# A change to a kernel

A Trainium2 kernel in raw Bass. Each change is traced through the code before it is run; then its result is given, and at the end why.

## The inputs

From the reference program:

~~~python
kernel_name = 'mk_conv_preact_d2_conv_nchw256_r2_dc9fe8'
~~~

The reference program's inputs, by name, type and shape:

~~~text
x: float32 [2, 128, 128, 128]
L0_conv_Wa: float32 [128, 128]
L0_conv_ba: float32 [128]
L0_conv_Wb: float32 [128, 128]
L0_conv_bb: float32 [128]
L0_conv_Wg: float32 [128, 128]
L0_conv_bg: float32 [128]
L0_conv_Wo: float32 [128, 128]
L0_conv_bo: float32 [128]
L1_conv_w_off: float32 [18, 128, 3, 3]
L1_conv_b_off: float32 [18]
L1_conv_w_def: float32 [128, 128, 3, 3]
~~~

## The kernel

This version passes the check below. Parts that the changes do not touch are left out, as marked.

~~~python
from contextlib import ExitStack
import concourse.bass as bass
from concourse import mybir
IMGS, CH, HH, WW = 2, 128, 128, 128
P = 128
GC = 4
GROUPS = IMGS * CH // GC
GPI = CH // GC
FG = GC * WW
TAPS, NOFF = 9, 18
REACH = 2
MARGIN = REACH + 1
BR, WC, UW = 8, 4, 64
HR = BR // 2
RPI, SIDES = HH // BR, WW // UW
BPI = RPI * SIDES
BANDS = IMGS * BPI
CENTERS = UW + 2
CW = CENTERS * HR
WINDOWS = -(-CENTERS // WC)
STEPS = WINDOWS - 1
WIN = WC * HR
SRC_R, SRC_C = BR + 2 * MARGIN, WC + 2 * REACH
NEAR_R = HR + 2 * REACH
COPIES = 2
WPIX = SRC_R * SRC_C
# ... lines 27 to 33 left out
BW = BR * UW
# ... lines 35 to 43 left out
F16 = mybir.dt.float16
# ... lines 45 to 49 left out
RAW_AT = 96
CONST_AT = RAW_AT + NOFF
BIAS_AT = CONST_AT + 2 + RAMPS
BIAS_PARTS = 3
SUM_ROWS = BIAS_AT + BIAS_PARTS
TROWS = 3
HALF = BW // 2
# ... lines 57 to 63 stand in the diff
W_STEPS = 16
FINAL_STEPS = 14
KROWS = CONE + CROWS
AXIS_ROWS = 32
OWN = 3 * TAPS
PIXEL_SCALE, WEIGHT_TOP = 128.0, 8192.0
DEF, OFF = 0, 1
def wait(eng, sem, n):
    if isinstance(n, int) and n <= 0:
        return
    eng.wait_ge(sem, n)
# ... lines 75 to 83 left out
def preact_conv_kernel(nc, x, Wa, ba, Wb, bb, Wg, bg, Wo, bo, w_off, b_off, w_def,
                       ident_d, group_mask_d, select_d, select_all_d, coords_d, out):
    with ExitStack() as ctx:
        def sb(name, shape, dt=F32):
            return ctx.enter_context(nc.sbuf_tensor(name, shape, dt))
        def sem(name):
            return ctx.enter_context(nc.semaphore(name))
# ... lines 91 to 95 left out
        pairs = [ctx.enter_context(nc.psum_tensor(f"pair{i}", [P, 2, 512], F32)) for i in range(2)]
        bank = [pairs[0][:, 0], pairs[0][:, 1], pairs[1][:, 0], pairs[1][:, 1]]
        bank += [ctx.enter_context(nc.psum_tensor(f"bank{i}", [P, 512], F32))[:]
                 for i in range(4, 8)]
        XR, BATCH = 8, 4
# ... lines 101 to 108 left out
        w_abg_hi, w_abg_lo = (abg_space[:, 3 * (i + 2) * P // 2:3 * (i + 3) * P // 2].bitcast(F16)
# ... lines 110 to 118 left out
        w_hi, w_lo = (sb(n, [P, TAPS, P], F16) for n in ("w_hi", "w_lo"))
        woff = sb("woff", [P, TAPS, 2 * 32], F16)
# ... lines 121 to 123 left out
        w_top_all, w_scale, unscale = (sb(n, [P, 2]) for n in ("w_top_all", "w_scale", "unscale"))
        select = sb("select", [SUM_ROWS, 2, P], F16)
        BR2 = XR // BATCH
        XA = 6
        weights = sb("weights", [P, 2, 2 * TAPS, CW])
        xg = (weights[:, 1].rearrange("p k c -> p (k c)")[:, 0:XR * FG]
# ... lines 130 to 137 left out
        ramps = z[:, 0].rearrange("p w r c -> p (w r c)")[:, 0:BW // 2].bitcast(BF16)
        samples_hi, samples_lo = (sb(n, [P, 2, 2 * TAPS, CW], F16)
# ... lines 140 to 152 left out
        s6 = sb("s6", [P, BATCH, 6])
# ... lines 154 to 163 left out
        norm_band = sb("norm_band", [P, 2, IMGS, BPI])
        raw = sb("raw", [P, RING * RB, PADC])
        far_raw = raw[:, 0:SRC_R, :].rearrange("p r w -> p (r w)")
# ... lines 167 to 175 stand in the diff
        zT_flat = zT[:, TAPS:].rearrange("p w c -> p (w c)")
        w_offs = zT_flat[:, 0:TAPS * NOFF].rearrange("p (k c) -> p k c", k=TAPS)
        select_all = (zT_flat[:, 2 * P:(2 + TAPS) * P].bitcast(BF16)
                      .rearrange("p (j c) -> p j c", j=NOFF))
        chosen = (zT_flat[:, (2 + TAPS) * P:(3 + TAPS) * P].bitcast(BF16)
                  .rearrange("p (h c) -> p h c", h=2))
        w_work = [weights[:, 0].rearrange("p k c -> p (k c)")[:, 0:TAPS * P],
                  weights[:, 0].rearrange("p k c -> p (k c)")[:, TAPS * P:TAPS * (P + NOFF)]]
# ... lines 184 to 187 left out
        w_his, w_los = ([both[0][:], both[1][:, :, 0:NOFF]]
# ... lines 189 to 192 left out
        bias_parts = (y[0:1, 1, :].bitcast(F16)[:, 0:BIAS_PARTS * 2 * P]
                      .rearrange("p (i c) -> p i c", i=BIAS_PARTS))
        far_band = sb("far_band", [BANDS, 1])
        far_any = sb("far_any", [1, 1])
        flags = sb("flags", [1, BANDS], I32)
# ... lines 198 to 201 left out
        middle = ramps[0:NOFF]
        parts = sb("parts", [P, BW], BF16)
        offs, rest = hy_far[0:NOFF, 0], hy_far[0:NOFF, 1]
        row_in, row_z, row_zT = (hy_far[:, 2, i * P:(i + 1) * P] for i in range(3))
        far_dist, far_hats = hx_far[:, 0:2], hx_far[:, 2:4]
        samples, far_weights = (weights[:, i].rearrange("p k c -> p (k c)")[:, 0:TAPS * BW]
# ... lines 208 to 218 left out
        select_set = sem("select_set")
# ... lines 220 to 255 left out
        final = sem("final")
        raw_in = [sem(f"raw_in{s}") for s in range(RING)]
        z_ready = sem("z_ready")
        z_near_ready = sem("z_near_ready")
# ... lines 260 to 265 stand in the diff
        dist_ready = sem("dist_ready")
        reached = sem("reached")
        hat_out = [sem(f"hat_out{s}") for s in range(AHEAD)]
        hat_in = [sem(f"hat_in{i}") for i in range(PIECES)]
# ... lines 270 to 275 stand in the diff
        sampled = sem("sampled")
        samples_ready = sem("samples_ready")
        lows_ready = sem("lows_ready")
        scaling = sem("scaling")
# ... lines 280 to 293 left out
        g_weights_ready, g_added, g_y_ready = (
            sem(f"g_{n}") for n in ("weights_ready", "added", "y_ready"))
# ... lines 296 to 327 left out
        B_T, B_A, B_B, B_G, B_AB, B_O, B_ST, B_W = range(8)
        B_OFF, B_CONV, B_ZT, B_S = 0, 2, 3, (4, 5, 6, 7)
# ... lines 330 to 336 left out
        def sampled_step(n, p):
            first, end = step_columns(p)
            return (bank[B_S[(STEPS * n + p) % len(B_S)]][:, 0:2 * TAPS * (end - first)]
                    .rearrange("p (k c) -> p k c", k=2 * TAPS))
# ... lines 341 to 347 stand in the diff
        def first_block(n):
            return n // BPI * BLOCKS + n % BPI // SIDES * (BR // RB)
        def last_unit(block):
            b = min(block % BLOCKS // (BR // RB), RPI - 1)
            return block // BLOCKS * BPI + b * SIDES + SIDES - 1
        def block_landed(block):
# ... lines 354 to 360 stand in the diff
                    if kind in stages and 0 <= m < BANDS:
                        stages[kind](m, m % 2, j)
        block = ctx.enter_context(nc.Block())
        @block.sync
        def _(sp):
# ... lines 366 to 384 left out
            sp.dma_start(bias_off[0:NOFF, :],
# ... lines 386 to 389 left out
            sp.wait_ge(select_set, 2)
            sp.dma_start(ramps[CONST_AT:CONST_AT + 1, :], coords_d[0:1]).then_inc(in_select, 16)
            def load_ramp(row, of, columns, source):
                for h in range(2):
                    sp.dma_start(
                        ramps[row:row + 1, :].rearrange("p (w h r) -> p h w r", h=2, r=HR)
                        [:, h, columns],
                        coords_d[of:of + 1, :].rearrange("p (w h r) -> p w h r", h=2, r=HR)
                        [:, source, h],
                        allow_slow_non_contiguous=True).then_inc(in_select, 16)
            for i in range(BIAS_PARTS):
                sp.dma_start(ramps[BIAS_AT + i:BIAS_AT + i + 1, :],
                             coords_d[0:1]).then_inc(in_select, 16)
            load_ramp(CONST_AT + 1, 1, slice(0, UW), slice(0, UW))
            load_ramp(CONST_AT + 2, 2, slice(0, UW), slice(0, UW))
            for kx in range(1, RAMPS):
                load_ramp(CONST_AT + 2 + kx, 2, slice(0, UW - kx), slice(kx, UW))
                load_ramp(CONST_AT + 2 + kx, 2, slice(UW - kx, UW), slice(UW % WC, UW % WC + kx))
            own = (select_d.rearrange("p (g k) (c r) -> p g c r k", g=TROWS, r=SRC_R))
            sp.dma_start(chosen[CONST_AT + 1:CONST_AT + 2, 0, 0:SRC_R * TAPS],
                         coords_d[0:1, 0:SRC_R * TAPS]).then_inc(in_select, 16)
            for g in range(TROWS):
                at = g * TROWS * SRC_R
                sp.dma_start(
                    chosen[CONST_AT:CONST_AT + 1, 0, at:at + TROWS * SRC_R]
# ... lines 415 to 418 left out
            for kx in range(TROWS):
                row = CONST_AT + 2 + kx
                sp.dma_start(across[row:row + 1, :, kx:kx + 1],
                             coords_d[0:1, 0:SRC_C * TROWS].rearrange("p (c k) -> p c k", k=1),
                             allow_slow_non_contiguous=True).then_inc(in_select, 16)
            for k in range(TAPS):
                sp.dma_start(
                    chosen[CONST_AT:CONST_AT + 1, 1, 0:SRC_C * TAPS]
# ... lines 427 to 430 left out
            sp.dma_start(bias_row[:, P + RAW_AT:P + CONST_AT],
# ... lines 432 to 439 left out
            def store_x1(g, s):
                wait(sp, x1_ready, g + 1)
                sp.dma_start(x1_groups[bass.ds(g, 1), MARGIN:MARGIN + HH]
                             .rearrange("g r f w -> (g r) f w"),
# ... lines 444 to 450 stand in the diff
                    sp.wait_ge(bias_set, BIAS_STEPS)
                    for i in range(BIAS_PARTS):
                        sp.dma_start(select[BIAS_AT + i:BIAS_AT + i + 1],
# ... lines 454 to 478 left out
            def spread_hats(n):
                sp.wait_ge(*hats_landed(n))
                for i in range(PIECES):
                    h, g = divmod(i, TROWS)
                    wait(sp, weights_ready, PIECES * (n - 1) + i + 1)
                    top = g + h * HR
# ... lines 485 to 496 left out
            def store_hats(n):
                sp.wait_ge(hats_ready, n + 1)
# ... lines 499 to 516 left out
            for n in range(BANDS + 2):
# ... lines 518 to 522 left out
                if n + 2 < BANDS:
                    spread_hats(n + 2)
                if n + AHEAD < BANDS:
                    store_hats(n + AHEAD)
            for s in range(2):
                sp.wait_ge(y_out[s], 16 * BANDS // SIDES // 2)
# ... lines 529 to 532 left out
            def far_band_io(img, b, side, n):
# ... lines 534 to 545 left out
                sp.dma_start(out[bass.ds(img, 1), :, bass.ds(b * BR, BR), side * UW:(side + 1) * UW]
                             .rearrange("b c r w -> (b c) r w"),
                             y[:, 0, 0:BW].rearrange("p (r w) -> p r w", r=BR)).then_inc(g_y_out, 16)
# ... lines 549 to 553 left out
        def _(pe):
# ... lines 555 to 570 left out
            def turn(g, s):
# ... lines 572 to 576 left out
                for f in range(GC):
                    mm = nc.tensor.transpose(bank[B_T][:, f * P:(f + 1) * P],
                                             xg[:, s, f * WW:(f + 1) * WW], ident[:])
                mm.then_inc(x_turned, 1)
            def gate(g):
                wait(pe, gated_ready, g + 1)
                wait(pe, x1_ready, g)
                for f in range(GC):
                    mm = nc.tensor.matmul(bank[B_O][:, f * P:(f + 1) * P],
                                          gated[:, f * P:(f + 1) * P], w_o[:],
                                          start=True, stop=True)
                mm.then_inc(o_done, 1)
# ... lines 589 to 592 left out
            for j in range(3):
                mm = nc.tensor.transpose(bank[B_W][0:1, j * P:(j + 1) * P], abg_most[:, j:j + 1],
                                         ident[:])
            mm.then_inc(abg, 1)
# ... lines 597 to 601 left out
            def group(g, s):
# ... lines 603 to 617 left out
                for f in range(GC):
                    columns = slice(f * P, (f + 1) * P)
                    for i, (part, w) in enumerate(((xT_hi, w_abg_hi), (xT_hi, w_abg_lo),
                                                   (xT_lo, w_abg_hi))):
                        mm = nc.tensor.matmul(bank[B_B][:, columns], part[:, columns], w[:, 1],
                                              start=(i == 0), stop=(i == 2))
                mm.then_inc(b_done, 1)
# ... lines 625 to 636 left out
                for f in range(GC):
                    mm = nc.tensor.matmul(bank[B_AB][:, f * P:(f + 1) * P],
                                          bm[:, f * P:(f + 1) * P], aT[:, f * P:(f + 1) * P],
                                          start=True, stop=True)
                mm.then_inc(ab_done, 1)
                if known and g == 4:
                    pe.wait_ge(scaling, 4)
                    for j in (DEF, OFF):
                        mm = nc.tensor.transpose(bank[B_W][0:1, j * P:(j + 1) * P],
                                                 w_most[:, j:j + 1], ident[:])
                    mm.then_inc(scaling, 1)
                elif known and g == 6:
# ... lines 649 to 660 left out
            def conv(n, u, k):
# ... lines 662 to 664 left out
                for w_part, part in ((w_hi, samples_hi), (w_lo, samples_hi), (w_hi, samples_lo)):
                    mm = nc.tensor.matmul(bank[B_CONV].rearrange("p (h c) -> p h c", h=2),
                                          w_part[:, k, :],
                                          part[:, u, k::TAPS, k % 3 * HR:k % 3 * HR + HALF],
                                          start=(k == 0 and (w_part, part) == (w_hi, samples_hi)),
                                          stop=(k == TAPS - 1 and part is samples_lo))
                if k == TAPS - 1:
                    mm.then_inc(conv_done, 1)
            def locate(n, u, _):
                pe.wait_ge(off_split, n + 1)
                wait(pe, dist_ready, n)
# ... lines 676 to 687 stand in the diff
                    wait(pe, weights_ready, PIECES * (n + 1))
                if p % 4 == 0:
                    a, v = zT_copied(n, p // 4)
# ... lines 691 to 695 left out
                for w in range(p, -(-end // WIN)):
                    c0, c1 = w * WIN, min((w + 1) * WIN, CW)
                    mm = nc.tensor.matmul(
                        sampled_step(n, p)[:, :, c0 - first:c1 - first],
                        zT[0:WPIX, u * WINDOWS + w, :],
                        weights[0:WPIX, u, :, c0:c1],
                        start=True, stop=True)
                mm.then_inc(sampled, 1)
            def turn_windows(n, u, g):
# ... lines 705 to 711 left out
                for w in ws:
                    mm = nc.tensor.transpose(
                        bank[B_ZT][0:WPIX, (w % 4) * P:(w % 4 + 1) * P],
                        z[:, u, w].rearrange("p r c -> p (r c)"),
                        ident[:])
                mm.then_inc(z_turned, 1)
            def convolve_offsets(left):
                q = 4
                for k in range(TAPS):
                    ky, kx = k // 3, k % 3
                    at = 32 * (k % q)
                    mm = nc.tensor.matmul(
                        bank[B_OFF][at:at + NOFF, :].rearrange("p (w r) -> p w r", r=BR),
                        w_offs[:, k, :],
                        raw[:, MARGIN - 1 + ky:MARGIN - 1 + ky + BR,
                            left + MARGIN - 1 + kx:left + MARGIN - 1 + kx + UW]
                        .rearrange("p r w -> p w r"),
                        start=(k < q), stop=(k + q >= TAPS), tile_position=(0, at))
                return mm
            def convolve_offset_parts(n):
                products = [(z_hi, k, 2 * 32, k % 2 * 64) for k in range(TAPS)]
                products += [(z_lo, k, 32, (64, 0, 96, 32)[k % 4]) for k in range(TAPS)]
                for i, (pixels, k, width, at) in enumerate(products):
                    if i == TAPS:
                        pe.wait_ge(z_lo_ready, n + 1)
                    ky, kx = k // 3, k % 3
                    mm = nc.tensor.matmul(
                        bank[B_OFF][at:at + width, :].rearrange("p (w r) -> p w r", r=BR),
                        woff[:, k, 0:width], pixels[:, kx:kx + UW, ky:ky + BR],
                        start=(i < 2), stop=(i + 4 >= len(products)), tile_position=(0, at))
                return mm
            def offsets(n, u, _):
# ... lines 744 to 746 left out
            pe.wait_ge(select_set, SELECT_STEPS)
            pe.wait_ge(bias_placed, 16 * BIAS_PARTS)
            pe.wait_ge(scaling, W_STEPS)
            bands(pe, {"c": conv, "Q": locate, "s": sample, "T": turn_windows, "O": offsets})
            pe.wait_ge(far_step, 1)
            nc.tensor.transpose(bank[B_OFF][0:BANDS, 0:P], farthest[:],
                                ident[:]).then_inc(far_step, 1)
            pe.wait_ge(far_step, 3)
            nc.tensor.transpose(bank[B_OFF][0:1, 0:BANDS], far_band[:],
                                ident[0:BANDS, 0:BANDS]).then_inc(far_step, 1)
            def far_band_products(img, b, side, n):
# ... lines 758 to 762 left out
                with pe.Fori(0, HH) as h:
# ... lines 764 to 767 left out
                    for k in range(TAPS):
                        for d in range(2):
                            mm = nc.tensor.matmul(pairs[0][:, d, :],
                                                  select_all[0:KROWS, 2 * k + d, :],
                                                  parts[0:KROWS, :], start=True, stop=True)
                        mm.then_inc(g_coord_done, 1)
# ... lines 774 to 779 left out
                for k in range(TAPS):
                    mm = nc.tensor.matmul(bank[B_CONV], w_defs[:, k, :], samples[:, k, :],
                                          start=(k == 0), stop=(k == TAPS - 1))
                mm.then_inc(g_conv_done, 1)
# ... lines 784 to 789 left out
        def _(act):
# ... lines 791 to 793 left out
            def norm_x(g, s):
# ... lines 795 to 800 left out
                nc.scalar.activation(xT[:], bank[B_T], ACT.Identity,
                                     bias=nbias[:, s // BATCH, s % BATCH:s % BATCH + 1],
                                     scale=rstd[:, s // BATCH, s % BATCH:s % BATCH + 1]
# ... lines 804 to 810 left out
            def group(g, s):
# ... lines 812 to 816 left out
                nc.scalar.activation(aT[:], bank[B_A], ACT.Identity, bias=bias_a[:],
                                     scale=abg_unscale[:, 0:1]).then_inc(aT_ready, 1)
# ... lines 819 to 822 left out
                nc.scalar.activation(gT[:], bank[B_G], ACT.Sigmoid, bias=bias_g[:],
                                     scale=abg_unscale[:, 2:3]).then_inc(gT_ready, 1)
            over(act, XR, XR, GROUPS, XR, group)
            def make_z(n, u, half):
# ... lines 827 to 840 left out
                done = nc.scalar.activation(
                    z[:, u, :, rows, :], patches, ACT.Relu,
                    bias=norm_band[:, 1].rearrange("p b n -> p (b n)")[:, n:n + 1],
                    scale=norm_band[:, 0].rearrange("p b n -> p (b n)")[:, n:n + 1])
                if rows.stop == SRC_R:
                    done.then_inc(z_ready, 1)
            def cast_z(n, u, half):
                if half == 1:
                    act.wait_ge(z_near_ready, n + 1)
                    wait(act, off_done, n)
                    nc.scalar.activation(z_hi[:], z_near[:], ACT.Copy).then_inc(z_hi_ready, 1)
# ... lines 852 to 859 left out
                for r0, r1, src in ((0, whole, at), (whole, BR + 2, 0)):
                    if r0 == r1:
                        continue
                    done = nc.scalar.activation(
                        z_near[:, :, r0:r1],
                        raw[:, src:src + r1 - r0, left:left + UW + 2].rearrange("p r w -> p w r"),
                        ACT.Relu,
                        bias=norm_band[:, 1].rearrange("p b n -> p (b n)")[:, n:n + 1],
                        scale=norm_band[:, 0].rearrange("p b n -> p (b n)")[:, n:n + 1])
# ... lines 869 to 879 stand in the diff
                wait(act, reached, n)
                nc.scalar.activation(dist[:], pairs[0][:], ACT.Abs).then_inc(dist_ready, 1)
            def copy_samples(n, u, p):
                wait(act, sampled, STEPS * n + p + 1)
                if p == 0:
                    wait(act, conv_done, n - 1)
                c0, c1 = step_columns(p)
                nc.scalar.activation(samples_hi[:, u, :, c0:c1], sampled_step(n, p),
                                     ACT.Copy).then_inc(samples_ready, 1)
            def copy_windows(n, u, g):
# ... lines 890 to 894 left out
                c, at = min(4, WINDOWS - 4 * g), u * WINDOWS + 4 * g
                nc.scalar.copy(zT[0:WPIX, at:at + c, :].rearrange("p w c -> p (w c)"),
                               bank[B_ZT][0:WPIX, 0:c * P]).then_inc(zT_a, 1)
            act.wait_ge(select_set, SELECT_STEPS)
# ... lines 899 to 905 stand in the diff
            nc.vector.memset(ones_row[:], 1.0).then_inc(const_set, 1)
            nc.vector.memset(minus_half[:], -0.5).then_inc(const_set, 1)
            def row_stats(g, s):
# ... lines 909 to 915 left out
            def deviations(c, s):
# ... lines 917 to 920 left out
                nc.vector.tensor_tensor(dev[:, s], mv[:, s, :, 0], mg[:, s, :, 0],
                                        ALU.subtract).then_inc(dev_ready, 1)
                dve.wait_ge(dev_ready, c + 1)
                nc.vector.tensor_tensor(dev2[:, s], dev[:, s], dev[:, s],
                                        ALU.mult).then_inc(dev2_ready, 1)
            def variance(c, s):
                dve.wait_ge(var_summed, c + 1)
                nc.vector.scalar_tensor_tensor(
                    out=spread[:, s], in0=bank[B_ST][:, 2 * BATCH:3 * BATCH], scalar=EPS,
                    in1=mg[:, s, :, 1], op0=ALU.add, op1=ALU.add).then_inc(spread_ready, 1)
                dve.wait_ge(spread_ready, c + 1)
                nc.vector.tensor_scalar(vare[:, s], spread[:, s], PIXEL_SCALE ** -2, None,
                                        ALU.mult).then_inc(vare_ready, 1)
            def norm_bias(c, s):
                dve.wait_ge(rstd_ready, c + 1)
                nc.vector.scalar_tensor_tensor(
                    out=nbias[:, s], in0=mg[:, s, :, 0], scalar=-1.0,
                    in1=rstd[:, s], op0=ALU.mult, op1=ALU.mult).then_inc(nb_ready, 1)
            def add_x(g, s):
# ... lines 940 to 947 left out
                nc.vector.tensor_tensor(
                    h, bank[B_O].rearrange("p (f w) -> p f w", f=GC),
                    x_bo[:, s % 2, :].rearrange("p (f w) -> p f w", f=GC),
                    ALU.add).then_inc(x1_ready, 1)
                dve.wait_ge(x1_ready, g + 1)
                nc.vector.bn_stats(s6[:, r, :], h).then_inc(bn2_done, 1)
            def x1_means(g, s):
                nc.vector.bn_aggr(mv1[:, s // BATCH, s % BATCH, :],
                                  s6[:, s % BATCH, :]).then_inc(mv1_ready, 1)
# ... lines 957 to 961 left out
            def largest_abg():
                dve.wait_ge(in_f32, 160)
                nc.vector.scalar_tensor_tensor(out=w_abg_work[:], in0=w_abg[:], scalar=-1.0,
                                               in1=w_abg[:], op0=ALU.mult,
# ... lines 966 to 969 left out
            def scale_abg():
# ... lines 971 to 978 left out
                nc.vector.tensor_scalar(abg_unscale[:], abg_top_all[:],
                                        1 / (PIXEL_SCALE * WEIGHT_TOP), None, ALU.mult)
                for j in range(3):
                    ins = nc.vector.tensor_scalar(w_abg_work[:, j], w_abg[:, j],
                                                  abg_scale[:, j:j + 1], WEIGHT_TOP, ALU.mult,
                                                  ALU.mult)
# ... lines 985 to 988 left out
                nc.vector.tensor_tensor(w_abg_lo[:], w_abg_work[:], w_abg_hi[:],
                                        ALU.subtract).then_inc(abg, 1)
            def scale_weights(g):
                if g == 2:
                    dve.wait_ge(in_def, 32)
                    dve.wait_ge(in_off, IN_OFF)
                    for j in (DEF, OFF):
                        nc.vector.scalar_tensor_tensor(
                            out=w_work[j], in0=w_flat[j], scalar=-1.0, in1=w_flat[j],
                            op0=ALU.mult, op1=ALU.max).then_inc(scaling, 1)
                elif g == 3:
                    dve.wait_ge(scaling, 2)
                    for j in (DEF, OFF):
                        nc.vector.tensor_reduce(w_most[:, j:j + 1], w_work[j], AX.X,
                                                ALU.max).then_inc(scaling, 1)
                elif g == 4:
                    dve.wait_ge(select_set, 2)
                    for t in range(TROWS):
                        at = t * TROWS * SRC_R
                        nc.vector.tensor_copy(
                            chosen[0:RAW_AT, 0, at:at + TROWS * SRC_R]
                            .rearrange("p (o k) -> p o k", k=TROWS),
                            select_all[0:RAW_AT, :, 0:SRC_R]
                            .rearrange("p (g k d) o -> p g d o k", g=TROWS, d=2)[:, t, 0])
                    nc.vector.tensor_copy(
                        chosen[0:RAW_AT, 1, 0:SRC_C * TAPS].rearrange("p (o k) -> p o k", k=TAPS),
                        select_all[0:RAW_AT, :, 0:SRC_C]
                        .rearrange("p (k d) o -> p d o k", d=2)[:, 1]).then_inc(select_set, 2)
                    for q in range(0, RAW_AT, 32):
                        nc.vector.tensor_copy(chosen[q:q + 32, 1, RAW_AT:RAW_AT + NOFF],
                                              ident[q:q + 32, q:q + NOFF]).then_inc(select_set, 1)
                elif g == 5:
                    dve.wait_ge(scaling, 5)
                    nc.vector.tensor_reduce(
                        w_top[:], bank[B_W][0:1, 0:2 * P].rearrange("p (j c) -> p j c", j=2),
                        AX.X, ALU.max).then_inc(scaling, 1)
# ... lines 1025 to 1033 stand in the diff
            for g in range(XA):
                row_stats(g, g)
                dve.wait_ge(bn_done, g + 1)
                row_means(g, g)
# ... lines 1038 to 1049 left out
            def group(g, s):
# ... lines 1051 to 1059 left out
                nc.vector.scalar_tensor_tensor(
# ... lines 1061 to 1064 left out
                    op0=ALU.mult, op1=ALU.add).then_inc(bm_ready, 1)
# ... lines 1066 to 1084 left out
                nc.vector.tensor_tensor(gated[:], bank[B_AB], gT[:],
                                        ALU.mult).then_inc(gated_ready, 1)
# ... lines 1087 to 1102 left out
            nc.vector.tensor_tensor(devs[:], mv2[:, :, 0], mg2[:, :, 0],
                                    ALU.subtract).then_inc(final, 1)
            dve.wait_ge(final, 3)
            nc.vector.tensor_tensor(devs2[:], devs[:], devs[:], ALU.mult).then_inc(final, 1)
            dve.wait_ge(final, 5)
            nc.vector.scalar_tensor_tensor(
                out=vare2[:], in0=bank[B_ST][:, 2 * GROUPS:3 * GROUPS], scalar=EPS,
                in1=mg2[:, :, 1], op0=ALU.add, op1=ALU.add).then_inc(final, 1)
            dve.wait_ge(final, 6)
            for j, per_group in enumerate((vare2[:], mg2[:, :, 0])):
                nc.vector.tensor_tensor(
                    picked[:, j], per_group.rearrange("p (b g) -> p b g", b=IMGS),
                    group_mask[:].rearrange("p (b g) -> p b g", b=1)
                    .broadcast_to([P, IMGS, GPI]), ALU.mult).then_inc(final, 1)
            dve.wait_ge(final, 8)
            for j in range(2):
                nc.vector.tensor_reduce(stats_c[:, j, :], picked[:, j], AX.X,
                                        ALU.add).then_inc(final, 1)
            dve.wait_ge(final, 11)
            nc.vector.scalar_tensor_tensor(
                out=norm_c[:, 1, :], in0=stats_c[:, 1, :], scalar=-1.0, in1=norm_c[:, 0, :],
                op0=ALU.mult, op1=ALU.mult).then_inc(final, 1)
            dve.wait_ge(final, 12)
            for j in range(2):
                nc.vector.tensor_scalar(
                    norm_band[:, j],
                    norm_c[:, j, :].rearrange("p (b n) -> p b n", n=1)
                    .broadcast_to([P, IMGS, BPI]), PIXEL_SCALE, None, ALU.mult).then_inc(final, 1)
            dve.wait_ge(pad_out, 16 * 3 * IMGS)
            nc.vector.memset(hx_flat, 0.0).then_inc(hats_cleared, 1)
            for r in range(BATCH):
# ... lines 1134 to 1147 stand in the diff
                    dve.wait_ge(*hats_landed(n - 1))
                nc.vector.tensor_scalar(hats[:], dist[:], -1.0, 0.0, ALU.add,
                                        ALU.min).then_inc(hats_ready, 1)
            def reach_of(n, u, _):
                dve.wait_ge(dist_ready, n + 1)
                nc.vector.tensor_reduce(farthest[RAW_AT:CONST_AT, bass.ds(n, 1)],
                                        dist[RAW_AT:CONST_AT, 1, :], AX.X,
                                        ALU.max).then_inc(reached, 1)
            def copy_samples_lo(n, u, p):
# ... lines 1157 to 1159 left out
                c0, c1 = step_columns(p)
                nc.vector.scalar_tensor_tensor(
                    out=samples_lo[:, u, :, c0:c1], in0=sampled_step(n, p),
                    scalar=1.0, in1=samples_hi[:, u, :, c0:c1],
                    op0=ALU.mult, op1=ALU.subtract).then_inc(lows_ready, 1)
            def split_z(n, u, half):
# ... lines 1166 to 1168 left out
                nc.vector.tensor_tensor(z_lo[:], z_near[:], z_hi[:],
                                        ALU.subtract).then_inc(z_lo_ready, 1)
            def copy_windows(n, u, g):
# ... lines 1172 to 1177 left out
                nc.vector.tensor_copy(zT[0:WPIX, at:at + c, :].rearrange("p w c -> p (w c)"),
                                      bank[B_ZT][0:WPIX, 0:c * P]).then_inc(zT_v, 1)
            def add_x1(n, u, k):
# ... lines 1181 to 1187 left out
                to = y[:, b % 2, :].rearrange("p (r w) -> p r w", r=BR)
                of = bank[B_CONV].rearrange("p (h w r) -> p h r w", h=2, r=HR)
                for h in range(2):
                    cut = min(max(whole - h * HR, 0), HR)
                    for r0, r1 in ((0, cut), (cut, HR)):
                        if r0 == r1:
                            continue
                        src = (at + h * HR + r0) % (RING * RB)
                        added = nc.vector.scalar_tensor_tensor(
                            out=to[:, h * HR + r0:h * HR + r1, left:left + UW],
                            in0=of[:, h, r0:r1], scalar=unscale[:, DEF:DEF + 1],
                            in1=raw[:, src:src + r1 - r0, MARGIN + left:MARGIN + left + UW],
                            op0=ALU.mult, op1=ALU.add)
                added.then_inc(y_ready, 1)
            dve.wait_ge(scaling, W_STEPS)
            bands(dve, {"c": add_x1, "P": split_offsets, "G": make_hats, "R": reach_of,
                        "s": copy_samples_lo, "T": copy_windows, "h": split_z})
            dve.wait_ge(reached, BANDS)
# ... lines 1206 to 1208 left out
            nc.vector.tensor_reduce(far_band[:], bank[B_OFF][0:BANDS, 0:P], AX.X,
                                    ALU.max).then_inc(far_step, 1)
            dve.wait_ge(far_step, 4)
            nc.vector.tensor_reduce(far_any[:], bank[B_OFF][0:1, 0:BANDS], AX.X,
                                    ALU.max).then_inc(far_step, 1)
            nc.vector.tensor_scalar(flags[:], bank[B_OFF][0:1, 0:BANDS], float(REACH),
# ... lines 1215 to 1222 left out
            def next_row(img, b):
                dve.wait_ge(band_row_set, img + b + 1)
                nc.vector.tensor_scalar(band_row[:], band_row[:], float(BR), None,
                                        ALU.add).then_inc(band_row_set, 1)
                dve.wait_ge(band_row_set, img + b + 2)
                after_wait(dve)
            def far_band_weights(img, b, side, n):
# ... lines 1230 to 1234 left out
                step(nc.vector.tensor_scalar(
                    norm_now[:], norm_band[:].rearrange("p j b n -> p j (b n)")
                    [:, :, bass.ds(n, 1)].rearrange("p j n -> p (j n)"), 1 / PIXEL_SCALE, None,
                    ALU.mult), 1)
                step(nc.vector.tensor_scalar(far_raw, far_raw, norm_now[:, 0:1],
                                             norm_now[:, 1:2], ALU.mult, ALU.add), 2)
# ... lines 1241 to 1243 left out
                step(nc.vector.tensor_scalar(offs, bank[B_OFF][0:NOFF, :], bias_off[0:NOFF, :], None,
                                             ALU.add), 3)
                for j in (1, 2, 3):
                    step(nc.vector.tensor_tensor(
                        offs, bank[B_OFF][32 * j:32 * j + NOFF, :], offs, ALU.add), 3 + j)
                step(nc.vector.tensor_copy(parts[PART0:PART0 + NOFF, :], offs), 7)
                step(nc.vector.tensor_tensor(rest, offs, parts[PART0:PART0 + NOFF, :],
                                             ALU.subtract), 8)
                step(nc.vector.tensor_copy(middle, rest), 9)
                step(nc.vector.tensor_tensor(parts[PART2:PART2 + NOFF, :], rest, middle,
                                             ALU.subtract), 10)
# ... lines 1255 to 1259 left out
                with dve.Fori(0, HH) as h:
# ... lines 1261 to 1269 left out
                    for k in range(TAPS):
# ... lines 1271 to 1282 left out
                        nc.vector.tensor_tensor(far_weights, far_hats[:, 0, :],
                                                far_hats[:, 1, :],
                                                ALU.mult).then_inc(g_weights_ready, 1)
                        dve.wait_ge(g_sampled, row * TAPS + k + 1)
                        nc.vector.tensor_tensor(samples[:, k, :], bank[B_S[0]],
                                                samples[:, k, :], ALU.add).then_inc(g_added, 1)
                    step(nc.vector.tensor_scalar(row_shift[:], row_shift[:], -1.0, None,
                                                 ALU.add), ROW_STEPS, at)
                dve.wait_ge(g_conv_done, n + 1)
                dve.wait_ge(g_res_in, 16 * n + 16)
                nc.vector.tensor_tensor(
                    y[:, 0, 0:BW].rearrange("p (r w) -> p r w", r=BR),
                    res[:, 0, :].rearrange("p (r w) -> p r w", r=BR),
                    bank[B_CONV].rearrange("p (w r) -> p r w", r=BR),
                    ALU.add).then_inc(g_y_ready, 1)
# ... lines 1298 to 1305 left out
        def _(pool):
# ... lines 1307 to 1309 left out
            nc.gpsimd.memset(chosen, 0.0).then_inc(select_set, 1)
            nc.gpsimd.memset(ramps[:], 0.0).then_inc(select_set, 1)
# ... lines 1312 to 1326 left out
            def low_x(g):
                wait(pool, xT_hi_ready, g + 1)
                nc.gpsimd.tensor_tensor(xT_lo[:], xT[:], xT_hi[:],
                                        ALU.subtract).then_inc(xT_lo_ready, 1)
            low_x(0)
            def split_bias(step):
                if step == 0:
                    pool.wait_ge(in_bias, 16)
                    of = bias_row[:, P + RAW_AT:P + CONST_AT]
# ... lines 1336 to 1347 left out
                else:
                    nc.gpsimd.tensor_tensor(bias_rest, left, bias_parts[:, step // 2],
                                            ALU.subtract).then_inc(bias_set, 1)
            def group(g, s):
# ... lines 1352 to 1358 left out
                nc.gpsimd.tensor_tensor(
# ... lines 1360 to 1362 left out
                    ALU.add).then_inc(xbo_ready, 1)
# ... lines 1364 to 1372 left out
                elif step == 1:
                    pool.wait_ge(scaling, 9)
                    for j in (DEF, OFF):
                        nc.gpsimd.tensor_scalar(
                            w_work[j], w_flat[j], w_scale[:, j:j + 1], WEIGHT_TOP,
                            ALU.mult, ALU.mult).then_inc(scaling, 1)
                elif step == 2:
                    pool.wait_ge(scaling, 11)
                    for j in (DEF, OFF):
                        nc.gpsimd.tensor_copy(w_his[j], w_split[j]).then_inc(scaling, 1)
                elif step == 3:
                    pool.wait_ge(scaling, 13)
                    for j in (DEF, OFF):
                        nc.gpsimd.tensor_tensor(w_los[j], w_split[j], w_his[j],
                                                ALU.subtract).then_inc(scaling, 1)
                    nc.gpsimd.tensor_scalar(
                        unscale[:], w_top_all[:], 1 / (PIXEL_SCALE * WEIGHT_TOP), None,
                        ALU.mult).then_inc(scaling, 1)
            over(pool, XR, XR, GROUPS, XR, group)
            pool.wait_ge(final, 10)
            nc.gpsimd.tensor_tensor(norm_c[:, 0, :], stats_c[:, 0, :], minus_half[:, 0:IMGS],
                                    ALU.pow).then_inc(final, 1)
# ... lines 1395 to 1412 stand in the diff
    import numpy as np
    import concourse.bacc as bacc
    from concourse.bass_utils import run_bass_kernel_spmd
    chan = np.arange(CH)
    group_mask = (chan[:, None] // GC == np.arange(GPI)[None]).astype(np.float32)
    select = np.zeros((2 * AXIS_ROWS, TAPS, WPIX), np.float32)
    select_all = np.zeros((P, NOFF, P), np.float32)
    q = np.arange(WPIX)
    for k in range(TAPS):
        for d in range(2):
            j = 2 * k + d
            for p, part in enumerate((PART0, PART1, PART2)):
                select[d * AXIS_ROWS + p * TAPS + k, k] = 1
# ... lines 1426 to 1428 left out
            select[d * AXIS_ROWS + OWN, k] = REACH + shift - own
            select[d * AXIS_ROWS + OWN + 1, k] = 1
            select_all[CONE, j] = (0, -1)[d] + shift - (0, 1)[d] * np.arange(P)
            select_all[CONE + (1, 3)[d], j] = 1
    w, r = np.divmod(np.arange(BW), BR)
    coords = np.stack([np.ones(BW), r, w % WC, w]).astype(ml_dtypes.bfloat16)
    arrays = {
        "x": x, "Wa": L0_conv_Wa, "ba": L0_conv_ba, "Wb": L0_conv_Wb, "bb": L0_conv_bb,
        "Wg": L0_conv_Wg, "bg": L0_conv_bg, "Wo": L0_conv_Wo, "bo": L0_conv_bo,
        "w_off": np.asarray(L1_conv_w_off).reshape(NOFF, CH, TAPS).transpose(1, 2, 0),
# ... lines 1439 to 1441 left out
        "select": select.astype(ml_dtypes.bfloat16),
# ... lines 1443 to 1451 left out
~~~

## The check

Each version is built for the chip and then run in the instruction-level simulator with its race detector on. The run must end, and the outputs must be finite and agree with the reference within bounds. A version can fail by a data race, a semaphore race, a deadlock, NaN or inf, wrong values, a read of memory that it has not written, or a refusal by the build. The simulator fills memory that was never written with NaN and refuses most reads of bytes that still belong to an earlier tile.

## Change 1, to the kernel above

~~~diff
--- before.py
+++ after.py
@@ -57,7 +57,9 @@
 CHUNK = TROWS * HALF
 PIECES = 2 * TAPS // TROWS
 IN_OFF = 16 * 3
-IN_SELECT, SELECT_STEPS = 16 * (29 + BIAS_PARTS), 8
+SUMS = 32 + NOFF
+PIECES_BEFORE_LOW, EDGES = 2, 4
+IN_SELECT, SELECT_STEPS = 16 * (29 + BIAS_PARTS), 9
 BIAS_STEPS = 8
 BAND_STEPS, ROW_STEPS = 12, 2 + 4 * TAPS
 ABG_STEPS = 11
@@ -167,9 +169,10 @@
         z_near = (abg_space[:, 0:(UW + 2) * (BR + 2)]
                   .rearrange("p (w r) -> p w r", w=UW + 2))
         z_hi, z_lo = (sb(n, [P, UW + 2, BR + 2], F16) for n in ("z_hi", "z_lo"))
-        offs_hi, offs_lo = (sb(n, [SUM_ROWS, BW], F16) for n in ("offs_hi", "offs_lo"))
+        offs_parts = sb("offs_parts", [SUM_ROWS, BW], F16)
         farthest = sb("farthest", [P, BANDS])
         dist = sb("dist", [P, 2, BW])
+        offs_far, offs_sum = (dist[0:64, i] for i in range(2))
         hats = sb("hats", [P, 2, BW])
         zT = sb("zT", [P, 2 * WINDOWS, P])
         w_defs = zT[:, 0:TAPS, :]
@@ -260,6 +263,8 @@
         z_hi_ready = sem("z_hi_ready")
         z_lo_ready = sem("z_lo_ready")
         off_done = sem("off_done")
+        off_far = sem("off_far")
+        off_summed = sem("off_summed")
         off_high = sem("off_high")
         off_split = sem("off_split")
         located = sem("located")
@@ -270,6 +275,7 @@
         hats_ready = sem("hats_ready")
         hats_cleared = sem("hats_cleared")
         weights_ready = sem("weights_ready")
+        edges_set = sem("edges_set")
         z_turned = sem("z_turned")
         zT_a = sem("zT_a")
         zT_v = sem("zT_v")
@@ -341,7 +347,7 @@
         def by_column_tap(tile):
             return tile.rearrange("p u (a b) c -> p u a b c", b=3)
         ORDER = [(step[0], int(step[1:])) for step in (
-            "h0 s0 s1 s2 k0 h1 c0 c1 s3 s4 T0 k1 z0 z1 O0 s5 s6 P0 k2 c2 c3 s7 s8 T1 c4 k3 c5 s9 s10 "
+            "h0 s0 s1 s2 k0 h1 c0 c1 s3 s4 T0 k1 z0 z1 O0 s5 P0 s6 p0 k2 c2 c3 s7 s8 T1 c4 k3 c5 s9 s10 "
             "Q0 k4 c6 G0 T2 s11 s12 c7 k5 T3 s13 s14 c8 T4 s15 R0").split()]
         def hats_landed(n):
             return hat_out[n % AHEAD], 16 * 2 * (COPIES + 1) * (n // AHEAD + 1)
@@ -354,7 +360,7 @@
             return raw_in[block % RING], 16 * (block // RING + 1)
         def bands(eng, stages):
             ahead = {"c": -1, "s": 0, "k": 1, "T": 1, "z": 2, "h": 3, "O": 3, "P": 3, "Q": 3,
-                     "G": 3, "R": 3}
+                     "G": 3, "R": 3, "p": 3}
             for n in range(-AHEAD, BANDS + 1):
                 for kind, j in ORDER:
                     m = n + ahead[kind]
@@ -444,7 +450,7 @@
                              x1g[:, s % BATCH]).then_inc(x1_out[s % BATCH], 16)
             def group(g, s):
                 if isinstance(g, int) and g == 5:
-                    sp.wait_ge(select_set, SELECT_STEPS - 1)
+                    sp.wait_ge(select_set, SELECT_STEPS - 2)
                     sp.dma_start(chosen[RAW_AT:RAW_AT + NOFF], chosen[0:NOFF]
                                  ).then_inc(in_select, 16)
                 if isinstance(g, int) and g == 7:
@@ -676,12 +682,9 @@
                 by_half = "p (w h r) -> p h w r"
                 for axis in range(2):
                     to = pairs[0][:, axis, :].rearrange("p (h w r) -> p h w r", h=2, r=HR)
-                    nc.tensor.matmul(to, select[:, axis, :],
-                                     offs_hi[:].rearrange(by_half, h=2, r=HR),
-                                     start=True, stop=False)
-                    mm = nc.tensor.matmul(to, select[0:CONST_AT, axis, :],
-                                          offs_lo[0:CONST_AT, :].rearrange(by_half, h=2, r=HR),
-                                          start=False, stop=True)
+                    mm = nc.tensor.matmul(to, select[:, axis, :],
+                                          offs_parts[:].rearrange(by_half, h=2, r=HR),
+                                          start=True, stop=True)
                 mm.then_inc(located, 1)
             def sample(n, u, p):
                 if p == 0:
@@ -869,11 +872,16 @@
                 done.then_inc(z_near_ready, 1)
             def evict_offsets(n, u, _):
                 act.wait_ge(off_done, n + 1)
+                wait(act, hats_ready, n)
+                wait(act, reached, n)
+                nc.scalar.activation(
+                    offs_far[0:SUMS, :], bank[B_OFF][64:64 + SUMS, :], ACT.Copy,
+                    scale=unscale[64:64 + SUMS, OFF:OFF + 1]).then_inc(off_far, 1)
+            def round_offsets(n, u, _):
+                act.wait_ge(off_summed, n + 1)
                 wait(act, located, n)
-                nc.scalar.activation(
-                    offs_hi[0:CONST_AT, :],
-                    bank[B_OFF][0:CONST_AT, :], ACT.Copy,
-                    scale=unscale[0:CONST_AT, OFF:OFF + 1]).then_inc(off_high, 1)
+                nc.scalar.activation(offs_parts[0:SUMS, :], offs_sum[0:SUMS, :],
+                                     ACT.Copy).then_inc(off_high, 1)
             def distances(n, u, _):
                 act.wait_ge(located, n + 1)
                 wait(act, hats_ready, n)
@@ -899,7 +907,7 @@
             act.wait_ge(scaling, W_STEPS)
             act.wait_ge(final, FINAL_STEPS)
             bands(act, {"Q": distances, "s": copy_samples, "T": copy_windows,
-                        "z": make_z, "h": cast_z, "O": evict_offsets})
+                        "z": make_z, "h": cast_z, "O": evict_offsets, "p": round_offsets})
         @block.vector
         def _(dve):
             nc.vector.memset(average[:], 1.0 / P).then_inc(const_set, 1)
@@ -1025,9 +1033,11 @@
                 elif g == 6:
                     dve.wait_ge(in_select, IN_SELECT + 16)
                     nc.vector.tensor_copy(select[0:BIAS_AT], chosen[0:BIAS_AT])
-                    nc.vector.tensor_copy(offs_hi[RAW_AT:SUM_ROWS, :],
+                    nc.vector.memset(offs_parts[:], 0.0).then_inc(select_set, 1)
+                elif g == 7:
+                    dve.wait_ge(select_set, SELECT_STEPS - 1)
+                    nc.vector.tensor_copy(offs_parts[RAW_AT:SUM_ROWS, :],
                                           ramps[RAW_AT:SUM_ROWS, :]).then_inc(select_set, 1)
-                elif g == 7:
                     dve.wait_ge(scaling, 7)
                     nc.vector.tensor_scalar(w_top_all[:], bank[B_W][:, 0:2], TINY, None,
                                             ALU.max).then_inc(scaling, 1)
@@ -1134,14 +1144,12 @@
                 dve.wait_ge(x1_out[r], 16 * GROUPS // BATCH)
             nc.vector.memset(hy_flat, 0.0).then_inc(hats_cleared, 1)
             def split_offsets(n, u, _):
-                dve.wait_ge(off_high, n + 1)
-                wait(dve, located, n)
+                dve.wait_ge(off_far, n + 1)
+                wait(dve, off_split, n)
                 nc.vector.scalar_tensor_tensor(
-                    out=offs_lo[0:CONST_AT, :],
-                    in0=bank[B_OFF][0:CONST_AT, :],
-                    scalar=unscale[0:CONST_AT, OFF:OFF + 1],
-                    in1=offs_hi[0:CONST_AT, :],
-                    op0=ALU.mult, op1=ALU.subtract).then_inc(off_split, 1)
+                    out=offs_sum[0:SUMS, :], in0=bank[B_OFF][0:SUMS, :],
+                    scalar=unscale[0:SUMS, OFF:OFF + 1], in1=offs_far[0:SUMS, :],
+                    op0=ALU.mult, op1=ALU.add).then_inc(off_summed, 1)
             def make_hats(n, u, _):
                 dve.wait_ge(dist_ready, n + 1)
                 if n > 0:
@@ -1395,18 +1403,30 @@
             for kx in range(3):
                 for c0, c1 in ((0, kx * HR), (kx * HR + HALF, CW)):
                     if c0 < c1:
-                        nc.gpsimd.memset(by_column_tap(weights)[0:WPIX, :, :, kx, c0:c1], 0.0)
+                        nc.gpsimd.memset(by_column_tap(weights)[0:WPIX, :, :, kx, c0:c1],
+                                         0.0).then_inc(edges_set, 1)
             def weigh(n, u, i):
                 pool.wait_ge(hat_in[i], 32 * n + 32)
                 if i == 0:
                     wait(pool, sampled, STEPS * (n - 1))
+                if i == PIECES_BEFORE_LOW and n + 2 < BANDS:
+                    pool.wait_ge(off_split, n + 3)
                 first = weights[0:WPIX, u, i * TROWS, :]
                 to = bass.AP(tensor=first.tensor, offset=first.offset,
                              ap=[first.ap[0], [CW + HR, TROWS], [1, HALF]])
                 nc.gpsimd.tensor_tensor(to, hy_all[0:WPIX, i * TROWS:(i + 1) * TROWS, :],
                                         hx_all[0:WPIX, i * TROWS:(i + 1) * TROWS, :],
                                         ALU.mult).then_inc(weights_ready, 1)
-            bands(pool, {"k": weigh})
+            def low_offsets(n, u, _):
+                pool.wait_ge(off_high, n + 1)
+                wait(pool, located, n)
+                if n >= 2:
+                    pool.wait_ge(weights_ready, PIECES * (n - 2) + PIECES_BEFORE_LOW)
+                else:
+                    pool.wait_ge(edges_set, EDGES)
+                nc.gpsimd.tensor_tensor(offs_parts[64:64 + SUMS, :], offs_sum[0:SUMS, :],
+                                        offs_parts[0:SUMS, :], ALU.subtract).then_inc(off_split, 1)
+            bands(pool, {"k": weigh, "p": low_offsets})
 def kernel(x, L0_conv_Wa, L0_conv_ba, L0_conv_Wb, L0_conv_bb, L0_conv_Wg, L0_conv_bg, L0_conv_Wo,
            L0_conv_bo, L1_conv_w_off, L1_conv_b_off, L1_conv_w_def):
     import ml_dtypes
~~~

### Trace

1. The diff, hunk by hunk.
- Constants: `SUMS` = 50, `PIECES_BEFORE_LOW` = 2, `EDGES` = 4, `SELECT_STEPS` 8 to 9.
- `offs_hi`, `offs_lo` become one F16 `offs_parts` [SUM_ROWS, 512]; `offs_far`, `offs_sum` alias `dist[0:64, 0]` and `dist[0:64, 1]`.
- New semaphores `off_far`, `off_summed`, `edges_set`.
- `ORDER`: `P0` moves before `s6`, `p0` follows; `ahead["p"]` = 3.
- SP: wait at g == 5 becomes `SELECT_STEPS - 2`.
- PE `locate`: one matmul per axis over `offs_parts`.
- ACT: `evict_offsets` writes `offs_far` from `bank[B_OFF][64:114]`; new `round_offsets` writes `offs_parts[0:50]`.
- DVE: memset of `offs_parts` at g == 6, ramp copy at g == 7; `split_offsets` writes `offs_sum`.
- Pool: memsets increment `edges_set`; `weigh` waits on `off_split`; new `low_offsets` writes `offs_parts[64:114]` and increments `off_split`.

2. `select_set` count. Pool gives 2, g == 4 gives 2 + 3, total 7. SP waits 9 - 2 = 7, as before. The memset gives 8; g == 7 waits for 8; the copy gives 9. PE and ACT wait for 9. `select` is written at g == 6 by a copy without increment, ahead of the memset in the DVE queue, which the Trainium skill, PSUM — Partial Sum Buffer, calls strict FIFO; the memset now carries the increment that the ramp copy carried. Counts agree.

3. `edges_set`. kx = 0: only (256, 264); kx = 1: (0, 4), (260, 264); kx = 2: (0, 8), and (264, 264) is empty. Four memsets, equal to `EDGES`.

4. Layout of `bank[B_OFF]`. `woff[:, k, 0:64]` on `z_hi` lands at 0 or 64. `z_lo` products of width 32 land at 64, 0, 96, 32. So each of the four quadrants holds 18 offset rows of partial sums: 0..17, 32..49, 64..81, 96..113. The old code copied rows 0..113 into `offs_hi` and `offs_lo`, and `select` summed all four: `chosen[0:RAW_AT]` is filled from `select_all`, and the SP copy fills `chosen[96:114]` from `chosen[0:18]`. New: `offs_sum[0:50]` = quadrant 0 + quadrant 2 and quadrant 1 + quadrant 3. The high part goes to rows 0..49, the low part to 64..113. Row 64 + j is the low part of row j, 96 + j of 32 + j; each carries offset j mod 32, matching `select`. Rows 50..63 are zero from the memset; rows 114 and up keep the ramps. The ramp copy also writes rows 96..113, which `low_offsets` overwrites before the first `locate`. The sum is preserved, provided `select` rows 64..81 equal rows 0..17, which the old four-quadrant sum already needed; the host lines setting `select_all` rows are left out. Rows 18..31 of PSUM are written, since widths 64 and 32 cover them.

5. Operand legality. ACT reads PSUM from partition 64 and writes SBUF from 0, `scale` at 64. DVE has one PSUM input, with `offs_far` and `unscale` both starting at 0. Pool reads `offs_sum[0:50]` (F32) and `offs_parts[0:50]` (F16), both at partition 0, all SBUF, writing from 64. Mixed dtypes on Pool already appear in `low_x`. A Pool output shifted by 64 partitions against its inputs: the Trainium skill does not say that it is refused; the build is the remaining risk here. `unscale` is [P, 2], written on all partitions by Pool before `scaling` reaches `W_STEPS`.

6. Aliases of `dist`. Band n: `evict_offsets` writes `dist[0:50, 0]` after `hats_ready >= n` and `reached >= n`, so `make_hats(n-1)` and `reach_of(n-1)` have read; both waited for `dist_ready >= n`, so `distances(n-1)` has written. `split_offsets(n)` writes `dist[0:50, 1]` after `off_far >= n+1`, and after `off_split >= n`, so Pool's earlier read is done. `distances(n)` overwrites all after `located >= n+1`, which follows `off_split >= n+1`, `off_high`, `off_summed`, `off_far`. The chain closes. `round_offsets(n-1)` reading `offs_sum` precedes `off_split >= n` through `off_high`.

7. `offs_parts`. Readers: `locate(n-1)` and `low_offsets(n-1)`. `round_offsets(n)` waits `located >= n`, which follows `off_split >= n`; Pool waits `located >= n` too. For n = 0 the memset and ramp copy are covered by ACT's wait on `select_set >= 9`; Pool inherits it through `off_high >= 1`. `locate(0)` waits for both.

8. PSUM `pairs[0]`: bank 0 is `B_OFF` and `locate` axis 0. ACT reads it, then DVE after `off_far`; no overlap. `locate(n)` writes after `off_split >= n+1`, hence after both reads. The waits of `offsets` on the next write are left out; bank 0's last reader before it is `distances`, unchanged in role. The removed DVE wait on `located` protected `offs_lo`, which is gone.

9. Pool order. In trip t, `low_offsets(t+3)` stands between `k1` and `k2` of band t+1. Its wait: 6(t+1) + 2, reached by k0 and k1 just issued. `weigh(t+1, 2)` waits `off_split >= t+4`, the increment of `low_offsets(t+3)` just before it. Trip 0: waits 8 and 4. Trip 60: band 63, waits 368 and 64; band 61 + 2 < 64 holds. Trip 61: band 62, condition false, no wait. Bands 0 and 1 wait on `edges_set >= 4`; band 2 (trip -1) waits for 2 after weigh(0, 0..1). This assumes AHEAD >= 3, its line left out. Every value is reachable, each semaphore has one incrementing stream.

10. Deadlock question: `low_offsets(t+3)` now sits behind `weigh(t+1, 0..1)` on Pool, and PE's `Q0` of trip t waits for it. `weigh(t+1, 0)` needs `sampled >= 16t`, that is sample(t-1) finished in trip t-1, and `hat_in` from `spread_hats(t+1)`. SP issues `spread_hats(n+2)` then `store_hats(n+AHEAD)` in trip n; `spread_hats(t+1)` is in SP trip t-1, ahead of it lie `store_hats` up to band t+1 (AHEAD 3), needing `hats_ready >= t+2`, from `G0` of trip t-2. Inside `spread_hats(t+1)`, piece i waits `weights_ready >= 6t + i + 1`, weigh(t) from trip t-1. The left-out SP lines 518 to 522 concern earlier work. No dependence on trip t's `Q0`. Reverse: `weigh(t+1, 2..5)` now wait for `off_high >= t+4`, needing PE `O0`, ACT `O0`, DVE `P0`, ACT `p0` of trip t. Those engines pass s0..s4 of band t first, and ACT s0..s6 before its `p0`, needing `weights_ready >= 6(t+1)` from trip t-1. ACT `O0` needs `hats_ready`, `reached >= t+3`, given by DVE `G0`, `R0` of trip t-1; `make_hats(t+2)` needs `hats_landed(t+1)`, stored in SP trip t-2. No cycle.

11. Weighing. No certain race, deadlock or value fault appears. The riskiest new access is the write of `offs_sum` and `offs_far` into `dist`, closed by `wait(act, hats_ready, n)`, `wait(act, reached, n)` and `wait(dve, off_split, n)`. A build refusal of the partition-shifted Pool output is the possible remainder. The forecast is a pass.

Verdict before the run: it passes the check (chance of passing: 80 in 100).

### Result

The version failed with a data race.

~~~text
RaceCondition: Serialization hazard (Pool instruction with Q7 core 0 writing SBUF partitions 64-79 then Pool instruction with Q7 core 4 writing SBUF partitions 64-79): the earlier instruction is Pool instruction #183 and engine Pool is only synchronized with Pool instructions through #182 when the current instruction issues; two Q7 cores both reading, or both writing, the same 16 SBUF partitions at the same time can corrupt data and hang the Pool engine (seen on trn2 hardware). Make the Pool engine wait for the earlier instruction's completion before it issues the current one.
Earlier instruction:
I-20760 :  PL TensorTensor wait:S[edges_set]>=4 out=[dt.float16@offs_parts_set+32768:[[512, 50], [1, 512]]] in=[dt.float32@dist_set+512:[[1024, 50], [1, 512]], dt.float16@offs_parts_set:[[512, 50], [1, 512]]] op=AluOpType.subtract  update:S[off_split]++1
Current instruction:
I-20762 :  PL TensorTensor wait:S[hat_in0]>=32 out=[dt.float32@weights_set:[[9504, 112], [268, 3], [1, 256]]] in=[dt.float32@hy_all_set:[[4608, 112], [1, 768]], dt.float32@hx_all_set:[[4608, 112], [1, 768]]] op=AluOpType.mult  update:S[weights_ready]++1
~~~

## Trying a fix

The message sets Pool #183, writing `offs_parts` from partition 64 for 50 partitions, against the next `weigh`, writing `weights` from partition 0 for 112. Cores count from the operand's start, so core 0 and core 4 both own 64-79. In the change, `low_offsets(0)` and `low_offsets(1)` fall in trips -3 and -2; trip -1 opens `weigh(0, 0)`. `low_offsets(1)` waits for `located >= 1`, hence #182 is known finished, but `weigh(0, 0)` waits only for `hat_in[0]`. The new `off_split` wait stands at piece 2 alone, which protects later boundaries, not this first one. The shifted `low_offsets` output set it off. A repair must make `weigh(0, 0)` wait for `off_split >= 2`; keeping it there leaves the piece order untouched.

~~~diff
--- before.py
+++ after.py
@@ -1410,4 +1410,6 @@
                 if i == 0:
                     wait(pool, sampled, STEPS * (n - 1))
+                    if n == 0:
+                        pool.wait_ge(off_split, 2)
                 if i == PIECES_BEFORE_LOW and n + 2 < BANDS:
                     pool.wait_ge(off_split, n + 3)
~~~

Both increments counted come from Pool instructions already queued, and the third, from `low_offsets(2)`, follows this wait, so neither a deadlock nor a semaphore race arises. From there each `low_offsets(n)` waits for pieces 0 and 1 of band n - 2, and piece 2 waits for it in turn; after the last one only `weigh` remains in `bands`. The remaining risk is a later fault in values or in left-out waits on `B_OFF`. Chance of passing: 88 in 100.

The patched version passed the check.

The run confirms that `pool.wait_ge(off_split, 2)` ahead of `weigh(0, 0)` removes the hazard; the patched version was not run on a chip. It cures the fault, since only `low_offsets` increments `off_split` and the second increment comes from `low_offsets(1)`. The "must" of the try is too strong: a wait for the same completion anywhere between the two instructions in Pool's queue would serve. The patch gives up the overlap of those two Pool instructions, once. The trips named rest on `AHEAD`, left out, but band 0 needs it to be at least 3.

## Why change 1 failed

The message gives the rule: two Q7 cores must not both read, or both write, the same 16 SBUF partitions at the same time, even in different tensors, so the later Pool instruction must wait for the earlier one's completion. Before the change, `weigh` had no shifted neighbour in `bands`.

The Trainium skill, GPSIMD Engine Reference, says consecutive Pool instructions are no barrier between cores. On trn2 this overlap has been seen to corrupt data and hang the engine; whether it occurs depends on timing.

The trace in hindsight. Step 9 missed it. It checked Pool's waits on its own semaphores only for reachability: "Every value is reachable". It never asked why Pool waits for an instruction it has just issued. Listing Pool's queue for the prologue trips shows the one shifted neighbour without a fence.

Step 5 saw the shift by 64 partitions but treated it as a build risk only and did not ask which core writes 64-79. The patched version keeps that shifted output and built, so the refusal feared in steps 5 and 11 is not a fault. Step 11's "No certain race" is false. Its choice of the writes into `dist` as the riskiest new access was also wrong: the fault lay in the write of `offs_parts[64:64 + SUMS, :]`. The counts 7, 8, 9, 4, 368 and 64 recount correctly.

To carry over. When a change adds a Pool compute instruction, list Pool's queue for the prologue trips as well as the steady ones, and count the Q7 cores from the start partition of each operand. Where different cores in two instructions both read, or both write, the same 16 partitions, even in different tensors, check that Pool waits for the earlier instruction's completion before it issues the later one.
